# A change to a kernel

A Trainium2 kernel in raw Bass. Each change is traced through the code before it is run; then its result is given, and at the end why.

## The inputs

The reference program's inputs, by name, type and shape:

~~~text
x: float32 [6250, 128]
src: int32 [106250]
dst: int32 [106250]
edge_weight: float32 [106250]
L0_gnn_weight: float32 [256, 128]
L1_gnn_W1: float32 [257, 128]
L1_gnn_b1: float32 [128]
L1_gnn_W2: float32 [128, 128]
L1_gnn_b2: float32 [128]
L1_gnn_U1: float32 [256, 128]
L1_gnn_c1: float32 [128]
L1_gnn_U2: float32 [128, 128]
L1_gnn_c2: float32 [128]
L2_gnn_mlp_w1: float32 [256, 64]
L2_gnn_mlp_b1: float32 [64]
L2_gnn_mlp_w2: float32 [64, 1]
L2_gnn_mlp_b2: float32 [1]
L2_gnn_conv_w: float32 [128, 128]
L2_gnn_conv_b: float32 [128]
L3_gnn_Wq: float32 [128, 128]
L3_gnn_bq: float32 [128]
L3_gnn_Wk: float32 [128, 128]
L3_gnn_bk: float32 [128]
L3_gnn_Wv: float32 [128, 128]
L3_gnn_bv: float32 [128]
L3_gnn_Wskip: float32 [128, 128]
L3_gnn_bskip: float32 [128]
L3_gnn_Wbeta: float32 [384, 1]
~~~

## The kernel

This version passes the check below. Parts that the changes do not touch are left out, as marked.

~~~python
from contextlib import ExitStack
import concourse.bass as bass
from concourse import mybir
F32 = mybir.dt.float32
I32 = mybir.dt.int32
BF16 = mybir.dt.bfloat16
U8 = mybir.dt.uint8
ALU = mybir.AluOpType
ACT = mybir.ActivationFunctionType
AX = mybir.AxisListType.X
P = 128
N, E, D = 6250, 106250, 128
HID = 64
HEADS, HEAD = 4, 32
BT = 4
BE = BT * P
SLOTS = 4
DEEP = 8
KEPT = 3
SET_UP = 32
TILES = -(-E // (P * BT * SLOTS)) * BT * SLOTS
BATCHES = TILES // BT
EP = TILES * P
GT = SLOTS * BT
GE = GT * P
GROUPS = TILES // GT
NT = -(-N // P)
NP = NT * P
NB = -(-NT // BT)
NSLOTS = 3
COMBS = 7
# ... lines 32 to 36 left out
HIGH = NP // P
# ... lines 38 to 40 left out
def need(eng, sem, n):
    eng.wait_ge(sem, n + 1)
def room(eng, sem, n, depth):
    if isinstance(n, int) and n < depth:
        return
    eng.wait_ge(sem, n - depth + 1)
def landed(eng, sems, k, r, dmas=1):
    eng.wait_ge(sems[k], 16 * dmas * (r + 1))
def stored(eng, sems, k, r, dmas=1):
# ... lines 50 to 52 left out
def pipeline(eng, count, slots, stages, first=0):
    lag_max = max(lag for lag, _ in stages)
    head = -(-(lag_max + slots) // slots)
    base, rounds = first // slots, count // slots
    def step(r0, k0, peeled):
        for lag, f in stages:
            q = k0 - lag
            k, r = q % slots, r0 + q // slots
            n = r * slots + k
            if peeled and not first <= n < count:
                continue
            f(n, k, r)
    for s in range(first, min(base + head, rounds) * slots):
        step(s // slots, s % slots, True)
    if rounds > base + head:
        with eng.Fori(base + head, rounds) as i:
            for k0 in range(slots):
                step(i, k0, False)
    for s in range(max(rounds, 0) * slots, count + lag_max):
        step(s // slots, s % slots, True)
class Phase:
# ... lines 74 to 77 left out
    def sb(self, name, shape, dtype=F32):
        return self.ctx.enter_context(self.nc.sbuf_tensor(f"{self.name}_{name}", shape, dtype))
    def ps(self, name, shape=(P, BE), dtype=F32):
        return self.ctx.enter_context(self.nc.psum_tensor(f"{self.name}_{name}", list(shape), dtype))
    def sem(self, name):
        s = self.nc.alloc_semaphore(name=f"{self.name}_{name}")
        self.sems.append(s)
        return s
    def slot_sems(self, name, count):
        return [self.sem(f"{name}{k}") for k in range(count)]
# ... lines 88 to 93 left out
class Chain:
    def __init__(self, eng, sem, per=0):
        self.eng, self.sem, self.per, self.j, self.n = eng, sem, per, 0, 0
    def item(self, n):
        assert self.j in (0, self.per), (self.j, self.per)
        self.n, self.j = n, 0
    def __call__(self, ins):
# ... lines 101 to 106 stand in the diff
    return slice(t * P, (t + 1) * P)
def build(nc, d, out):
    with ExitStack() as ctx:
        def sb(name, shape, dtype=F32):
            return ctx.enter_context(nc.sbuf_tensor(name, shape, dtype))
# ... lines 112 to 114 left out
        g["ident"] = sb("ident", [P, P])
        g["ones"] = sb("ones", [1, P])
        g["src"] = sb("src", [P, TILES + SLOTS * BT], I32)
        g["x"] = sb("x", [P, NT, D])
        g["last"] = sb("last", [P, NT], I32)
        g["first"] = sb("first", [P, NT], I32)
# ... lines 121 to 128 left out
        g["follow"] = [sb("w_W1", [P, 2 * D]), sb("w_M1", [P, W2 + HID]), sb("w_Wkvq", [P, 3 * D])]
        g["skip_dot"] = sb("skip_dot", [P, NT])
# ... lines 131 to 150 left out
        g["head_of"] = sb("head_of", [P, -(-TILES // P)], I32)
# ... lines 152 to 155 left out
            g["xT"] = early.enter_context(nc.sbuf_tensor("xT_early", [P, NT * P], F32))
# ... lines 157 to 169 left out
        g["xT"] = sb("xT", [P, NT * P])
# ... lines 171 to 173 left out
class Setup:
    def __init__(self, ph, d, g):
        self.d, self.g = d, g
        self.dst = [ph.sb(f"dst{j}", [P, TILES], I32) for j in range(3)]
        self.far = [ph.sb(f"far{j}", [P, TILES], BF16) for j in range(2)]
        self.src, self.low = ph.sb("src", [P, TILES], I32), ph.sb("low", [P, TILES], BF16)
        self.low8 = ph.sb("low8", [P, TILES], U8)
        self.heads, self.tails = ph.sb("heads", [1, TILES], I32), ph.sb("tails", [1, TILES + 1], I32)
        self.opens = ph.sb("opens", [1, 2, TILES], BF16)
# ... lines 183 to 189 stand in the diff
        self.loads = [
            (w["W0x"][:, :], d["L0_gnn_weight"][0:D, :]), (w["W0a"][:, :], d["L0_gnn_weight"][D:2 * D, :]),
            (max_in[:, 0:D], d["L1_gnn_W1"][0:D, :]), (max_in[:, D:2 * D], d["L1_gnn_W1"][D:2 * D, :]),
# ... lines 193 to 207 left out
            (wide["b2"][:, :], line(d["L1_gnn_b2"]).to_broadcast([P, D])),
            (wide["conv_b"][:, :], line(d["L2_gnn_conv_b"]).to_broadcast([P, D])),
            (wide["bskip"][:, :], line(d["L3_gnn_bskip"]).to_broadcast([P, D])),
# ... lines 211 to 219 stand in the diff
        sp.dma_start(self.heads[:, :], d["dst_lane"][0:1, :]).then_inc(self.s_rim, 16)
        sp.dma_start(self.tails[:, 1:TILES + 1], d["dst_lane"][P - 1:P, :]).then_inc(self.s_rim, 16)
        sp.dma_start(self.tails[:, 0:1], d["dst"][0:1].rearrange("(a n) -> a n", a=1)).then_inc(self.s_rim, 16)
    def sync_rows(self, sp):
        g, d, chunk = self.g, self.d, lambda a: a.rearrange("(p i) -> p i", p=P)
# ... lines 225 to 247 stand in the diff
        for to, a in self.loads:
            act.dma_start(to, a).then_inc(self.s_w, 16)
        for n in range(NB):
# ... lines 251 to 266 stand in the diff
        gp.wait_ge(self.s_id, 1)
        gp.affine_select(out=ident[:, :], in_=ident[:, :], compare_op=ALU.not_equal, fill=1.0, base=0,
                         pattern=[[-1, P]], channel_multiplier=1).then_inc(self.s_id, 1)
    def vector_first(self, v):
        g, dst, far, half_i, halves, opens = self.g, self.dst, self.far, self.half_i, self.halves, self.opens
        link = Chain(v, self.s_link)
        v.memset(g["ones"][:, :], 1.0)
        v.wait_ge(self.s_dst, 64)
        v.tensor_tensor(g["same_c"][:, :], dst[1][:, :], dst[0][:, :], ALU.is_equal).then_inc(self.s_mask, 1)
        link(v.tensor_tensor(far[0][:, :], dst[1][:, :], dst[0][:, :], ALU.not_equal))
        v.tensor_scalar(far[0][:, :], far[0][:, :], FAR, None, ALU.mult).then_inc(self.s_mask, 1)
        link(v.tensor_tensor(far[1][:, :], dst[1][:, :], dst[2][:, :], ALU.not_equal))
        v.tensor_scalar(far[1][:, :], far[1][:, :], FAR, None, ALU.mult).then_inc(self.s_mask, 1)
        link(v.tensor_scalar(self.src[:, :], self.src[:, :], P - 1, None, ALU.bitwise_and))
        v.tensor_copy(self.low8[:, :], self.src[:, :])
        v.tensor_copy(self.low[:, :], self.src[:, :]).then_inc(self.s_mask, 1)
        link(v.tensor_scalar(half_i[0][:, :], dst[1][:, :], LO, None, ALU.arith_shift_right))
        v.tensor_copy(halves[0][:, :], half_i[0][:, :]).then_inc(self.s_mask, 1)
        link(v.tensor_scalar(half_i[1][:, :], dst[1][:, :], P - 1, None, ALU.bitwise_and))
        v.tensor_copy(halves[1][:, :], half_i[1][:, :]).then_inc(self.s_mask, 1)
        v.wait_ge(self.s_rim, 48)
        v.tensor_tensor(opens[:, 0, :], self.heads[:, :], self.tails[:, 0:TILES], ALU.not_equal)
        link(v.tensor_tensor(opens[:, 1, :], self.heads[:, :], self.tails[:, 1:TILES + 1], ALU.not_equal))
        link(v.tensor_scalar(opens[:, :, :], opens[:, :, :], FAR, None, ALU.mult))
        v.tensor_tensor(opens[:, 1, :], opens[:, 1, :], opens[:, 0, :], ALU.min).then_inc(self.s_open, 1)
# ... lines 292 to 298 left out
        self.before, self.base = ph.sb("rbefore", [RANK_ROWS, 1]), ph.sb("rbase", [RANK_ROWS, 2, RANK_TILES])
        self.base_i = ph.sb("rbase_i", [RANK_ROWS, 2, RANK_TILES], I32)
        self.local = ph.sb("rlocal", [P, TILES])
        self.batch_base, self.tile_off = ph.sb("rbatch_base", [1, BATCHES], I32), ph.sb("rtile_off", [1, TILES], I32)
        self.s_rows, self.s_link, self.s_cum, self.s_local, self.s_before, self.s_turned, self.s_lane, self.s_base, self.s_kept, self.s_line = (
            ph.sem(n) for n in ("rrows", "rlink", "rcum", "rlocal", "rbefore", "rturned", "rlane", "rbase", "rkept", "rline"))
    def sync_first(self, sp):
        rows_of = lambda a: a.rearrange("(p i) -> p i", p=RANK_ROWS)
        sp.dma_start(self.now[:, :], rows_of(self.d["dst"][1:1 + EP])).then_inc(self.s_rows, 16)
        sp.dma_start(self.prev[:, :], rows_of(self.d["dst"][0:EP])).then_inc(self.s_rows, 16)
# ... lines 309 to 311 left out
        sp.dma_start(self.g["tile_off"].rearrange("(p t) -> p t", p=RANK_ROWS), self.base_i[:, 1, :]).then_inc(self.s_kept, 16)
        sp.wait_ge(self.s_kept, 32)
        sp.dma_start(self.batch_base[:, :], self.g["batch_base"].unsqueeze(0)).then_inc(self.s_line, 16)
        sp.dma_start(self.tile_off[:, :], self.g["tile_off"].unsqueeze(0)).then_inc(self.s_line, 16)
    def tensor_first(self, pe, tri, s_tri, s_id, pR, p_before):
        pe.wait_ge(s_tri, 2)
        pe.wait_ge(self.s_cum, 1)
        pe.matmul(p_before[0:RANK_ROWS, 0:1], tri[0:RANK_ROWS, 0:RANK_ROWS], self.cum[:, RANK_TILES * P - 1:RANK_TILES * P], start=True, stop=True).then_inc(self.s_before, 1)
        pe.wait_ge(s_id, 2)
        pe.wait_ge(self.s_local, 1)
        for j in range(RANK_TILES):
            m = pe.transpose(pR[j // BT][:, j % BT * RANK_ROWS:(j % BT + 1) * RANK_ROWS], self.mark[:, cols(j)], self.g["ident"][0:RANK_ROWS, 0:RANK_ROWS])
        m.then_inc(self.s_turned, 1)
    def vector_first(self, v, pR, p_before):
        link = Chain(v, self.s_link)
# ... lines 327 to 337 left out
        own = batched(self.base[:, 0, :])
# ... lines 339 to 352 left out
        self.dst, self.work = (ph.sb(n, [P, TILES], I32) for n in ("dst", "dwork"))
        self.low, self.high = g["dlow"], g["dhigh"]
# ... lines 355 to 358 left out
        self.count = ph.sb("count", [P, HIGH])
        self.upto, self.before = ph.sb("upto", [HIGH, P]), ph.sb("before", [HIGH, 1])
# ... lines 361 to 380 left out
        gp.affine_select(out=self.tri[:, :], in_=self.tri[:, :], compare_op=ALU.is_gt, fill=0.0, base=0,
                         pattern=[[1, P]], channel_multiplier=-1).then_inc(self.s_tri, 1)
# ... lines 383 to 385 left out
    def sync_stage(self, sp):
        seed = self.g["seed"].rearrange("(p t) f -> p t f", p=P)
        def fill(n, k, r):
            if k % SLOTS == 0:
                stored(sp, self.s_fill, k // SLOTS, r)
                sp.dma_start(seed[:, bass.ds(n * BT, GT), :], self.zero[:, :].unsqueeze(1).to_broadcast([P, GT, D])).then_inc(self.s_fill[k // SLOTS], 16)
        return fill
# ... lines 393 to 429 left out
        def count(n, k, r):
            need(pe, self.s_hot, n)
            h = k % self.HOTS
            for t in range(self.HT):
                m = pe.matmul(self.p_count[:, 0:HIGH], self.hot_low[h][:, t, :], self.hot_high[h][:, t, :],
                              start=False, stop=False, skip_group_check=True)
            m.then_inc(self.s_hist, 1)
# ... lines 437 to 452 left out
        g, link = self.g, Chain(v, self.s_link)
# ... lines 454 to 479 left out
        link(v.tensor_copy(g["node_base"][:, :], self.base[:, :]))
# ... lines 481 to 501 left out
        link(v.tensor_copy(g["first"][:, :], a[:, :]))
def edge_buffers(ph, width, depth=DEEP):
    gath = [ph.sb(f"gath{k}", [P, BT, width]) for k in range(depth)]
    return gath, ph.slot_sems("gath", depth), ph.sem("go")
def gatherer(gp, g, table, gath, s_gath, s_go, s_free, pace, s_copied=None):
# ... lines 507 to 519 left out
                                  in_offset=bass.IndirectOffsetOnAxis(ap=g["src"][:, tile:tile + 1], axis=0)).then_inc(s_gath[k], 16)
# ... lines 521 to 526 left out
def edges_sum(nc, d, g):
    with Phase(nc, "L0") as ph:
        gath, s_gath, s_go = edge_buffers(ph, D)
        pick = [ph.sb(f"pick{k}", [P, BT, P]) for k in range(SLOTS)]
# ... lines 531 to 537 stand in the diff
        sums = g["sums"]
        turns = [half + j * 2 * DEEP for j in range(5)] + [BATCHES]
        stretches = [(turns[j], turns[j + 1], range(3 * j, min(3 * j + 3, NB))) for j in range(5)]
# ... lines 541 to 552 stand in the diff
        @block.gpsimd
        def _(gp):
            setup.pool_first(gp)
            beside.pool_before(gp)
            gp.wait_ge(setup.s_src, 16)
            gatherer(gp, g, d["x"], gath, s_gath, s_go, s_turn, [])
# ... lines 559 to 585 stand in the diff
        def _(v):
            row = beside.row[:, 0:P]
            def marks(n, k, r):
                room(v, s_turn, n, SLOTS)
                v.tensor_tensor(pick[k % SLOTS][:, :, :], row.unsqueeze(1).to_broadcast([P, BT, P]),
                                ranks.local[:, bass.ds(n * BT, BT)].unsqueeze(2).to_broadcast([P, BT, P]), ALU.is_equal).then_inc(s_pick, 1)
            def add(n, k, r):
                at = v.value_load(ranks.batch_base[0:1, bass.ds(n, 1)], min_val=0, max_val=NP - 1)
                need(v, s_turn, n)
                room(v, s_add, n, 1)
# ... lines 596 to 602 stand in the diff
            v.wait_ge(ranks.s_line, 32)
            pipeline(v, half, DEEP, [(0, marks), (0, beside.vector_stage(v)), (1, add)])
            beside.vector_after(v)
            for first, end, parts in stretches:
                for n in parts:
# ... lines 608 to 618 stand in the diff
        room(pe, s_back, n, 2)
        for t in range(BT):
            m = pe.transpose(pB[k % 2][:, cols(t)], acc[k][:, cols(t)], g["ident"][:, :])
        m.then_inc(s_ret, 1)
    return ret
def store_rows(eng, run, back, s_back, s_out):
    def store(n, k, r):
# ... lines 626 to 639 left out
        slot = lambda name, shape, dtype=F32: [ph.sb(f"{name}{k}", shape, dtype) for k in range(SLOTS)]
        mask, low = [ph.sb(f"mask{k}", [P, SLOTS * BE], U8) for k in range(DEEP // SLOTS)], [ph.sb(f"low{k}", [P, BE], BF16) for k in range(2)]
        sent, scaled, back = (slot(n, [P, BT, D]) for n in ("sent", "scaled", "back"))
        acc, hot_low, off_high = slot("acc", [P, BE]), slot("hotl", [P, BE], BF16), slot("offh", [P, BT, HIGH])
        scale, total = slot("scale", [P, BT]), slot("total", [P, BT])
        part = [ph.sb(f"part{k}", [P, BT, HIGH]) for k in range(2)]
        kept_low, lane, row, high = g["kept_low"], g["lane"], g["row"], g["high"]
        pT = [ph.ps(f"pT{k}") for k in range(2)]
        pB = [ph.ps(f"pB{k}") for k in range(2)]
        pL = [ph.ps(f"pL{k}") for k in range(2)]
        s_hotl, s_offh, s_look, s_part, s_scale, s_turn, s_scan, s_ret, s_back, s_sum, s_mgo, s_hotk, s_gated = (ph.sem(n) for n in
            ("hotl", "offh", "look", "part", "scale", "turn", "scan", "ret", "back", "sum", "mgo", "hotk", "gated"))
        s_sent, s_out = (ph.slot_sems(n, SLOTS) for n in ("sent", "out"))
        s_low = ph.slot_sems("low", DEEP // SLOTS)
        s_mask = ph.slot_sems("mask", DEEP // SLOTS)
        run = g["run"].rearrange("(p t) f -> p t f", p=P)
        table = g["sent"].rearrange("(p t) f -> p t f", p=P)
# ... lines 657 to 758 left out
        gath, s_gath, s_go = edge_buffers(ph, D)
        slot = lambda name, width=BE, dtype=F32: [ph.sb(f"{name}{k}", [P, width], dtype) for k in range(SLOTS)]
        weight = ph.sb("weight", [P, TILES])
        same, fresh = [ph.sb(f"same{k}", [P, GE], U8) for k in range(2)], slot("fresh", BE, BF16)
        far = ph.sb("far", [P, 1])
        seed, sent, dest, pre, hid, acc = (slot(n) for n in ("seed", "sent", "dest", "pre", "hid", "acc"))
        back = [ph.sb(f"back{k}", [P, BT, D]) for k in range(SLOTS)]
        pA = [ph.ps(f"pA{k}") for k in range(2)]
# ... lines 767 to 769 left out
        s_wt, s_sent, s_turn, s_turns, s_dest, s_pre, s_hid, s_msg, s_max, s_ret, s_back = (ph.sem(n) for n in
            ("wt", "sent", "turn", "turns", "dest", "pre", "hid", "msg", "max", "ret", "back"))
        s_seed, s_out = (ph.slot_sems(n, SLOTS) for n in ("seed", "out"))
        s_same = ph.slot_sems("same", 2)
        s_own, s_kept, s_mgo, s_far, s_fresh = (ph.sem(n) for n in ("own", "kept", "mgo", "far", "fresh"))
# ... lines 775 to 871 left out
        gath, s_gath, s_go = edge_buffers(ph, W2)
        slot = lambda name, width=BE, dtype=F32, p=HID: [ph.sb(f"{name}{k}", [p, width], dtype) for k in range(SLOTS)]
        same, seed = [ph.sb(f"same{k}", [HID, GE], U8) for k in range(2)], slot("seed", BT * HID, F32, P)
# ... lines 875 to 878 left out
        parts = [ph.sb(f"parts{k}", [P, GT, 3], BF16) for k in range(DEEP // SLOTS)]
# ... lines 880 to 883 left out
        pA = [ph.ps(f"pA{k}") for k in range(2)]
# ... lines 885 to 888 left out
        s_turn, s_turns, s_dest, s_pre, s_hid, s_dot, s_z, s_tgo, s_ew, s_iota, s_row, s_link, s_parts, s_hot, s_hist, s_deg, s_high, s_split = (
            ph.sem(n) for n in ("turn", "turns", "dest", "pre", "hid", "dot", "z", "tgo", "ew", "iota", "row", "link", "parts", "hot", "hist", "deg",
                                "high", "split"))
        s_same, s_seed = ph.slot_sems("same", 2), ph.slot_sems("seed", SLOTS)
# ... lines 893 to 935 left out
            def count(n, k, r):
                need(pe, s_hot, n)
                for t in range(BT):
                    m = pe.matmul(pH[:, 0:ONE], hot_low[k % SLOTS][:, t, :], hot_part[k % SLOTS][:, t, :, :].rearrange("p j h -> p (j h)"),
                                  start=False, stop=False, skip_group_check=True)
                m.then_inc(s_hist, 1)
# ... lines 942 to 953 left out
            v.tensor_scalar(work[:, :], g["src"][:, 0:TILES], LO, None, ALU.arith_shift_right).then_inc(s_prep, 1)
# ... lines 955 to 1026 left out
GROW = GT * HEADS
# ... lines 1028 to 1307 left out
def steps(count, slots, stages):
    for s in range(count + max(lag for lag, _ in stages)):
        for lag, f in stages:
            n = s - lag
            if 0 <= n < count:
                f(n, n % slots, n // slots)
def tiles_of(n):
    return range(n * BT, min((n + 1) * BT, NT))
def by_tile(table):
    return table.rearrange("(t p) f -> p t f", p=P)
def nodes(nc, g, layer, out):
# ... lines 1319 to 1321 left out
    table = g["run3"] if last_layer else g["run"]
    index = g["last3"] if last_layer else g["last"]
    with Phase(nc, f"N{layer}") as ph:
        if last_layer:
# ... lines 1326 to 1336 stand in the diff
    link(b)
    for t in range(m):
        b = v.bn_aggr(mv[k][:, t, :], st[k][:, t, :])
    b.then_inc(s_var, 1)
def inverse(v, n, m, k, link, mv, std, inv, off, s_std, s_inv):
    need(v, s_std, n)
    link(v.reciprocal(inv[k][:, 0:m], std[k][:, 0:m]))
    v.scalar_tensor_tensor(off[k][:, 0:m], mv[k][:, 0:m, 0], -1.0, inv[k][:, 0:m], ALU.mult, ALU.mult).then_inc(s_inv, 1)
def root_of(act, n, m, k, mv, std, eps, s_var, s_std):
    need(act, s_var, n)
    act.activation(std[k][:, 0:m], mv[k][:, 0:m, 1], ACT.Sqrt, bias=eps[:, 0:1]).then_inc(s_std, 1)
def normed(act, g, n, first, m, k, y, inv, off, s_inv, s_xn):
    need(act, s_inv, n)
    for t in range(m):
        a = act.activation(g["x"][:, first + t, :], y[k][:, t, :], ACT.Identity, bias=off[k][:, t:t + 1], scale=inv[k][:, t:t + 1])
    a.then_inc(s_xn, 1)
def nodes_on(nc, ph, g, layer, table, index):
    w, wide = g["w"], g["wide"]
    follow = g["follow"][layer]
    fw = follow.shape[1]
    cw = {0: 2 * D, 1: W2 + D, 2: 3 * D}[layer]
# ... lines 1358 to 1363 stand in the diff
    agg, y = slot("agg", [P, BT, D]), slot("y", [P, BT, D])
    comb = [ph.sb(f"comb{k}", [P, BT, cw]) for k in range(COMBS)]
    st, mv, std, inv, off = (slot(n, s) for n, s in (("st", [P, BT, 6]), ("mv", [P, BT, 2]), ("std", [P, BT]), ("inv", [P, BT]), ("off", [P, BT])))
    eps = ph.sb("eps", [P, 1])
# ... lines 1368 to 1374 stand in the diff
        part, base = (slot(n, [P, BT, D]) for n in ("part", "base"))
        square, weight = ph.sb("square", [P, NT]), ph.sb("weight", [P, NT])
        w_skip, junk = ph.sb("w_skip", [P, D]), ph.sb("junk", [P, BT, D])
    pA, pU, pX = (ph.ps(n) for n in ("pA", "pU", "pX"))
    pY = ph.ps("pY")
    pT = [ph.ps(f"pT{j}") for j in range(ring)]
# ... lines 1381 to 1416 stand in the diff
        def store(n, k, r):
            sp.wait_ge(s_comb, bank_at(n) + banks(n))
# ... lines 1419 to 1437 stand in the diff
            room(pe, s_aT, n, 1)
            for t in range(count(n)):
                m = pe.transpose(pA[:, cols(t)], agg[k][:, t, :], g["ident"][:, :])
            m.then_inc(s_turn, 1)
# ... lines 1442 to 1445 left out
        def result(n, k, r):
# ... lines 1447 to 1455 left out
                    m = pe.matmul(pY[:, cols(t)], uT[k][:, cols(t)], w["U2"][:, :], start=True, stop=True)
            m.then_inc(s_y, 1)
        def turn_new(n, k, r):
# ... lines 1459 to 1481 stand in the diff
    def _(v):
        link = Chain(v, s_link)
        v.memset(eps[:, :], EPS).then_inc(s_eps, 1)
        if cw > fw:
            for k in range(COMBS):
                v.memset(comb[k][:, :, fw:cw], 0.0).then_inc(s_pad, 1)
        if layer == 2:
            link(v.tensor_tensor(weight[:, :], g["dinv"][:, :], g["has"][:, :], ALU.mult))
            link(v.tensor_tensor(w_skip[:, :], wide["beta"][:, D:2 * D], wide["beta"][:, 2 * D:3 * D], ALU.subtract))
            v.tensor_tensor(square[:, :], g["dinv"][:, :], g["dinv"][:, :], ALU.mult).then_inc(s_eps, 1)
# ... lines 1492 to 1502 stand in the diff
                v.wait_ge(s_got[n], 16 * m)
                room(v, s_turn, n, NSLOTS)
                mine, sums = got[:, span(n), :], agg[k][:, 0:m, :]
                link(v.tensor_tensor(sums, mine, tiled(wide["b2"][:, :], m), ALU.add))
                v.tensor_tensor(sums, sums, over(g["has"][:, span(n)], m), ALU.mult).then_inc(s_agg, 1)
                v.tensor_tensor(g["x"][:, span(n), :], g["x"][:, span(n), :], tiled(wide["c2"][:, :], m), ALU.add).then_inc(s_plus, 1)
# ... lines 1509 to 1513 left out
        def gather_up(n, k, r):
            m = count(n)
            mine = y[k][:, 0:m, :]
            if layer < 2:
                if layer == 1:
                    need(v, s_plus, n)
                need(v, s_y, n)
                room(v, s_xn, n, NSLOTS)
                if layer == 1:
# ... lines 1523 to 1529 stand in the diff
                need(v, s_part, n)
# ... lines 1531 to 1544 stand in the diff
                v.wait_ge(s_scat[k], scattered(n - COMBS))
                v.wait_ge(s_tout[k], 16 * outs * (n // COMBS))
            for j in range(banks(n)):
                v.wait_ge(s_tab, bank_at(n) + j + 1)
                v.tensor_tensor(comb[k][:, j, 0:fw], pT[j][:, 0:fw], wide["kvq"][:, :], ALU.add).then_inc(s_comb, 1)
        def keep_root(n, k, r):
            need(v, s_root, n)
            m = count(n)
            v.tensor_tensor(own_rows[:, span(n), :], (pA, pU)[n % 2][:, 0:m * P].rearrange("p (t f) -> p t f", t=m), tiled(wide["bskip"][:, :], m),
# ... lines 1554 to 1563 stand in the diff
    def _(act):
        def copy_agg(n, k, r):
            need(act, s_turn, n)
            room(act, s_u if layer == 1 else s_y, n, NSLOTS)
            act.activation(aT[k][:, 0:count(n) * P], pA[:, 0:count(n) * P], ACT.Copy).then_inc(s_aT, 1)
# ... lines 1569 to 1571 left out
            act.activation(uT[k][:, 0:count(n) * P], u[k][:, 0:count(n) * P], ACT.Relu).then_inc(s_uT, 1)
        def own(n, k, r):
# ... lines 1574 to 1585 stand in the diff
        def keep_tables(n, k, r):
            k = n % COMBS
            if n >= COMBS:
# ... lines 1589 to 1602 stand in the diff
    RUNS, MOST = len(OUT_RUNS) - 1, 8
    slot = lambda name, shape: [ph.sb(f"{name}{k}", shape) for k in range(BT)]
    got = ph.sb("got", [P, NT, W3])
    sums, y, inv_den = slot("sums", [P, MOST, D]), slot("y", [P, MOST, D]), slot("inv_den", [P, MOST, HEADS])
    st, mv = slot("st", [P, MOST, 6]), slot("mv", [P, MOST, 2])
    std, inv, off, dot, beta, rest = (slot(n, [P, MOST]) for n in ("std", "inv", "off", "dot", "beta", "rest"))
    eps, junk, w_out = ph.sb("eps", [P, 1]), ph.sb("junk", [P, MOST, D]), ph.sb("w_out", [P, D])
# ... lines 1610 to 1734 left out
~~~

## The check

Each version is built for the chip and then run in the instruction-level simulator with its race detector on. The run must end, and the outputs must be finite and agree with the reference within bounds. A version can fail by a data race, a semaphore race, a deadlock, NaN or inf, wrong values, a read of memory that it has not written, or a refusal by the build. The simulator fills memory that was never written with NaN and refuses most reads of bytes that still belong to an earlier tile. The race detector takes semaphore waits and drains, with what follows from them, as order. Queue order serves between TensorE's matmuls and transposes, except in the row-tile case below; on another engine it does not order a compute instruction's write after an earlier compute instruction's read, whatever the distance. It also counts as data races, when nothing orders them, two engines on one PSUM bank and 32-partition quadrant, reads included; two matmuls from different row tiles of one tiling mode into one bank and quadrant; and two Pool instructions in which different Q7 cores both read or both write the same 16 partitions, the cores being counted from each operand's start partition. A wait on an engine's compute instruction covers its earlier compute instructions. Most reads of SBUF or PSUM bytes last written under another tensor's name are refused, padding included.

## Change 1, to the kernel above

~~~diff
--- before.py
+++ after.py
@@ -101,6 +101,8 @@
         self.j += 1
         ins.then_inc(self.sem, 1)
         self.eng.wait_ge(self.sem, self.n * self.per + self.j)
+def values(nc, eng, line, most):
+    return nc.values_load_multi_w_load_instructions(line, engines=[eng.engine], min_val=0, max_val=most)[1]
 def rows(tile):
     return tile.rearrange("p a b -> p (a b)")
 def cols(t):
@@ -183,7 +185,7 @@
         self.half_i = [ph.sb(f"half_i{j}", [P, TILES], I32) for j in range(2)]
         self.halves = [ph.sb(f"half{j}", [P, TILES], BF16) for j in range(2)]
         (self.s_src, self.s_dst, self.s_w, self.s_x, self.s_same, self.s_id, self.s_mask, self.s_tp, self.s_tc, self.s_link,
-         self.s_rim, self.s_open) = (ph.sem(n) for n in ("src", "dst", "w", "x", "same", "id", "mask", "tp", "tc", "slink", "rim", "open"))
+         self.s_rim, self.s_open, self.s_marks) = (ph.sem(n) for n in ("src", "dst", "w", "x", "same", "id", "mask", "tp", "tc", "slink", "rim", "open", "marks"))
         w, wide = g["w"], g["wide"]
         max_in, gate_in, att_in = g["follow"]
         line = lambda a: a.rearrange("(a n) -> a n", a=1)
@@ -211,9 +213,10 @@
             (wide["m2"][:, :], line(d["L2_gnn_mlp_b2"]).to_broadcast([P, 1]))]
         self.loads += [(wide["beta"][:, j * D:(j + 1) * D],
                         d["L3_gnn_Wbeta"][j * D:(j + 1) * D, :].rearrange("n a -> a n").to_broadcast([P, D])) for j in range(3)]
+    def sync_src(self, sp):
+        sp.dma_start(self.g["src"][:, :], self.d["src"]).then_inc(self.s_src, 16)
     def sync_first(self, sp):
         d, chunk = self.d, lambda a: a.rearrange("(p i) -> p i", p=P)
-        sp.dma_start(self.g["src"][:, :], d["src"]).then_inc(self.s_src, 16)
         for j in range(3):
             sp.dma_start(self.dst[j][:, :], chunk(d["dst"][j:j + EP])).then_inc(self.s_dst, 16)
         sp.dma_start(self.src[:, :], chunk(d["src_row"])).then_inc(self.s_dst, 16)
@@ -225,23 +228,24 @@
         sp.wait_ge(self.s_mask, 1)
         sp.dma_start(chunk(g["same8"]), g["same_c"][:, :]).then_inc(self.s_same, 16)
         sp.wait_ge(self.s_mask, 2)
-        sp.dma_start(chunk(g["fresh"]), self.far[0][:, :]).then_inc(self.s_w, 16)
+        sp.dma_start(chunk(g["fresh"]), self.far[0][:, :]).then_inc(self.s_marks, 16)
         sp.wait_ge(self.s_mask, 3)
-        sp.dma_start(chunk(g["ends"]), self.far[1][:, :]).then_inc(self.s_w, 16)
+        sp.dma_start(chunk(g["ends"]), self.far[1][:, :]).then_inc(self.s_marks, 16)
         sp.wait_ge(self.s_mask, 4)
-        sp.dma_start(chunk(g["low"]), self.low[:, :]).then_inc(self.s_w, 16)
-        sp.dma_start(chunk(g["low8"]), self.low8[:, :]).then_inc(self.s_w, 16)
+        sp.dma_start(chunk(g["low"]), self.low[:, :]).then_inc(self.s_marks, 16)
+        sp.dma_start(chunk(g["low8"]), self.low8[:, :]).then_inc(self.s_marks, 16)
         for j in range(2):
             sp.wait_ge(self.s_mask, 5 + j)
-            sp.dma_start(chunk(g["dst2"][j, :]), self.halves[j][:, :]).then_inc(self.s_w, 16)
+            sp.dma_start(chunk(g["dst2"][j, :]), self.halves[j][:, :]).then_inc(self.s_marks, 16)
         sp.wait_ge(self.s_open, 1)
-        sp.dma_start(g["open"].rearrange("(a j) t -> a j t", a=1), self.opens[:, :, :]).then_inc(self.s_w, 16)
+        sp.dma_start(g["open"].rearrange("(a j) t -> a j t", a=1), self.opens[:, :, :]).then_inc(self.s_marks, 16)
         whole = TILES // P
-        sp.dma_start(g["head_of"][:, 0:whole], d["dst_lane"][0:1, 0:whole * P].rearrange("a (c p) -> p (a c)", p=P), allow_slow_non_contiguous=True).then_inc(self.s_w, 16)
-        sp.dma_start(g["head_of"][0:TILES - whole * P, whole:whole + 1], d["dst_lane"][0:1, whole * P:TILES].rearrange("a p -> p a"), allow_slow_non_contiguous=True).then_inc(self.s_w, 16)
+        sp.dma_start(g["head_of"][:, 0:whole], d["dst_lane"][0:1, 0:whole * P].rearrange("a (c p) -> p (a c)", p=P), allow_slow_non_contiguous=True).then_inc(self.s_marks, 16)
+        sp.dma_start(g["head_of"][0:TILES - whole * P, whole:whole + 1], d["dst_lane"][0:1, whole * P:TILES].rearrange("a p -> p a"), allow_slow_non_contiguous=True).then_inc(self.s_marks, 16)
         sp.wait_ge(self.s_same, 16)
     def sync_last(self, sp):
-        sp.wait_ge(self.s_w, 16 * (len(self.loads) + 9))
+        sp.wait_ge(self.s_w, 16 * len(self.loads))
+        sp.wait_ge(self.s_marks, 16 * 9)
     def scalar_first(self, act, pX):
         d, g = self.d, self.g
         act.dma_start(g["x"][:, :, :], by_tile(d["x"])).then_inc(self.s_x, 16)
@@ -251,16 +255,13 @@
             need(act, self.s_tp, n)
             m = len(tiles_of(n)) * P
             act.activation(g["xT"][:, n * BE:n * BE + m], pX[n % 2][:, 0:m], ACT.Copy).then_inc(self.s_tc, 1)
-    def tensor_first(self, pe, pX):
+    def turn_x(self, pe, pX, n):
         g = self.g
-        pe.wait_ge(self.s_id, 2)
         pe.wait_ge(self.s_x, 16)
-        for n in range(NB):
-            room(pe, self.s_tc, n, 2)
-            for t in tiles_of(n):
-                m = pe.transpose(pX[n % 2][:, cols(t - n * BT)], g["x"][:, t, :], g["ident"][:, :])
-            m.then_inc(self.s_tp, 1)
-        pe.wait_ge(self.s_tc, NB)
+        room(pe, self.s_tc, n, 2)
+        for t in tiles_of(n):
+            m = pe.transpose(pX[n % 2][:, cols(t - n * BT)], g["x"][:, t, :], g["ident"][:, :])
+        m.then_inc(self.s_tp, 1)
     def pool_first(self, gp):
         ident = self.g["ident"]
         gp.memset(ident[:, :], 0.0).then_inc(self.s_id, 1)
@@ -531,7 +532,7 @@
         pW = [ph.ps(f"pW{k}") for k in range(2)]
         pR = [ph.ps(f"pR{k}") for k in range(2)]
         s_turn, s_pick, s_add, s_zero = (ph.sem(n) for n in ("turn", "pick", "add", "cleared"))
-        pX = [ph.ps("pX"), pW[1]]
+        pX = ph.ps("pX")
         setup, beside, ranks = Setup(ph, d, g), NodeEdges(ph, d, g), Ranks(ph, d, g)
         half = beside.STEPS
         s_own, s_added = ph.sem("own"), ph.sem("added")
@@ -541,12 +542,13 @@
         block = ph.block()
         @block.sync
         def _(sp):
-            setup.sync_first(sp)
+            setup.sync_src(sp)
             ranks.sync_first(sp)
             beside.sync_before(sp)
+            setup.sync_first(sp)
             ranks.sync_lines(sp)
+            pipeline(sp, BATCHES, DEEP, [(0, beside.sync_stage(sp))])
             setup.sync_rows(sp)
-            pipeline(sp, BATCHES, DEEP, [(0, beside.sync_stage(sp))])
             beside.sync_after(sp)
             beside.all_filled(sp)
             setup.sync_last(sp)
@@ -559,27 +561,29 @@
         @block.tensor
         def _(pe):
             ranks.tensor_first(pe, beside.tri, beside.s_tri, setup.s_id, pR, pW[0])
-            setup.tensor_first(pe, pX)
             def into_ranks(n, k, r):
                 need(pe, s_pick, n)
                 room(pe, s_add, n, 2)
                 pe.matmul(pW[k % 2][:, :], beside.nought[:, :], nought_row, start=True, stop=False, skip_group_check=True)
+                at = values(nc, pe, ranks.tile_off[0:1, bass.ds(n * BT, BT)], BE - P)
                 landed(pe, s_gath, k, r, BT)
                 for t in range(BT):
-                    at = pe.value_load(ranks.tile_off[0:1, bass.ds(n * BT + t, 1)], min_val=0, max_val=BE - P) if t else 0
-                    m = pe.matmul(pW[k % 2][:, bass.ds(at, P)], gath[k][:, t, :], pick[k % SLOTS][:, t, :], start=False, stop=t == BT - 1, skip_group_check=True)
+                    m = pe.matmul(pW[k % 2][:, bass.ds(at[t], P)], gath[k][:, t, :], pick[k % SLOTS][:, t, :], start=False, stop=t == BT - 1, skip_group_check=True)
                 m.then_inc(s_turn, 1)
             nought_row = beside.nought[:, 0:1].to_broadcast([P, BE])
             beside.tensor_before(pe)
             pe.wait_ge(ranks.s_line, 32)
             pipeline(pe, half, DEEP, [(0, into_ranks), (1, beside.tensor_stage(pe))])
             beside.tensor_after(pe)
-            pe.wait_ge(setup.s_w, 16 * (len(setup.loads) + 9))
+            pe.wait_ge(setup.s_w, 16 * len(setup.loads))
             for first, end, parts in stretches:
                 for n in parts:
+                    setup.turn_x(pe, pR, n)
+                for n in parts:
+                    need(pe, setup.s_tc, n)
                     room(pe, s_added, n, 1)
                     for t in tiles_of(n):
-                        m = pe.matmul(pX[0][:, cols(t - n * BT)], g["xT"][:, cols(t)], g["w"]["W0x"][:, :], start=True, stop=True)
+                        m = pe.matmul(pX[:, cols(t - n * BT)], g["xT"][:, cols(t)], g["w"]["W0x"][:, :], start=True, stop=True)
                     m.then_inc(s_own, 1)
                 pipeline(pe, end, DEEP, [(0, into_ranks)], first=first)
         @block.vector
@@ -596,7 +600,6 @@
                 here = sums[:, bass.ds(at, BE)]
                 v.tensor_tensor(here, here, pW[k % 2][:, :], ALU.add).then_inc(s_add, 1)
             ranks.vector_first(v, pR, pW[0])
-            setup.vector_first(v)
             v.memset(sums[:, :], 0.0).then_inc(s_zero, 1)
             beside.vector_before(v)
             v.wait_ge(s_zero, 1)
@@ -608,11 +611,13 @@
                     need(v, s_own, n)
                     m = len(tiles_of(n))
                     mine = g["x"][:, n * BT:n * BT + m, :]
-                    v.tensor_tensor(mine, pX[0][:, 0:m * P].rearrange("p (t f) -> p t f", t=m), mine, ALU.add).then_inc(s_added, 1)
+                    v.tensor_tensor(mine, pX[:, 0:m * P].rearrange("p (t f) -> p t f", t=m), mine, ALU.add).then_inc(s_added, 1)
                 pipeline(v, end, DEEP, [(0, marks), (1, add)], first=first)
+                if first == half:
+                    setup.vector_first(v)
         @block.scalar
         def _(act):
-            setup.scalar_first(act, pX)
+            setup.scalar_first(act, pR)
 def turn_back(pe, g, acc, pB, s_acc, s_back, s_ret):
     def ret(n, k, r):
         need(pe, s_acc, n)
@@ -1326,11 +1331,6 @@
             nodes_out(nc, ph, g, out, table, index)
         else:
             nodes_on(nc, ph, g, layer, table, index)
-def fetch_rows(gp, index, table, got, s_got, s_go):
-    for n in range(NB):
-        for tile in tiles_of(n):
-            gp.indirect_dma_start(out=got[:, tile, :], out_offset=None, in_=table,
-                                  in_offset=bass.IndirectOffsetOnAxis(ap=index[:, tile:tile + 1], axis=0)).then_inc(s_got[n], 16)
 def centred(v, m, k, link, y, st, mv, s_var):
     for t in range(m):
         b = v.bn_stats(st[k][:, t, :], y[k][:, t, :])
@@ -1358,6 +1358,7 @@
     seed_at = {0: D, 1: W2, 2: 2 * D}[layer]
     to, tw = {0: (g["tab"], D), 1: (g["tab_h"], W2), 2: (g["tab_kv"], 2 * D)}[layer]
     per = BE // fw
+    RUNS = len(NODE_RUNS) - 1
     ring = BT // per
     slot = lambda name, shape, dtype=F32: [ph.sb(f"{name}{k}", shape, dtype) for k in range(NSLOTS)]
     got = ph.sb("got", [P, NT, D]) if layer else None
@@ -1368,7 +1369,7 @@
     if layer < 2:
         aT = slot("aT", [P, BE])
     if layer == 0:
-        win, s_win = slot("win", [P, BT, P]), ph.sem("win")
+        win, s_win = ph.sb("win", [P, NT, P]), ph.slot_sems("win", RUNS)
     if layer == 1:
         uT, u = slot("uT", [P, BE]), slot("u", [P, BE])
     if layer == 2:
@@ -1381,36 +1382,40 @@
     (s_go, s_gz, s_agg, s_turn, s_aT, s_u, s_uT, s_y, s_sum, s_var, s_std, s_inv, s_xn, s_turnx, s_xnT, s_tab, s_comb, s_link, s_eps, s_part,
      s_pad, s_cgo, s_pre, s_plus, s_root, s_kept) = (ph.sem(n) for n in ("go", "gz", "agg", "turn", "aT", "u", "uT", "y", "sum", "var", "std", "inv", "xn", "turnx", "xnT", "tab",
                                          "comb", "link", "eps", "part", "pad", "cgo", "pre", "plus", "root", "kept"))
-    s_got = ph.slot_sems("got", NB)
-    s_own = ph.slot_sems("own", NB if layer == 2 else 0)
+    s_got = ph.slot_sems("got", RUNS)
+    s_own = ph.slot_sems("own", RUNS if layer == 2 else 0)
     s_scat, s_tout = (ph.slot_sems(n, COMBS) for n in ("scat", "tout"))
     block = ph.block()
     own_rows = g["xT"].rearrange("p (t f) -> p t f", f=D)
-    banks = lambda n: -(-len(tiles_of(n)) // per)
-    bank_at = lambda n: n * ring
+    tiles = lambda n: range(NODE_RUNS[n], NODE_RUNS[n + 1])
+    head = lambda n: NODE_RUNS[n]
+    count = lambda n: NODE_RUNS[n + 1] - NODE_RUNS[n]
+    banks = lambda n: -(-count(n) // per)
+    bank_at = lambda n: sum(banks(q) for q in range(n))
     outs = 2 if layer == 2 else 1
-    span = lambda n: slice(n * BT, n * BT + len(tiles_of(n)))
-    flat = lambda n: slice(n * BE, n * BE + len(tiles_of(n)) * P)
-    count = lambda n: len(tiles_of(n))
+    span = lambda n: slice(head(n), head(n) + count(n))
+    flat = lambda n: slice(head(n) * P, (head(n) + count(n)) * P)
     over = lambda a, m: a.unsqueeze(2).to_broadcast([P, m, D])
     tiled = lambda a, m: a.unsqueeze(1).to_broadcast([P, m, D])
     def scattered(n):
         return 16 * sum(count(q) for q in range(n % COMBS, n + 1, COMBS))
     @block.gpsimd
     def _(gp):
-        if layer:
-            fetch_rows(gp, index, table, got, s_got, s_go)
+        for n in range(RUNS if layer else 0):
+            for tile in tiles(n):
+                gp.indirect_dma_start(out=got[:, tile, :], out_offset=None, in_=table,
+                                      in_offset=bass.IndirectOffsetOnAxis(ap=index[:, tile:tile + 1], axis=0)).then_inc(s_got[n], 16)
         def scatter(n, k, r):
             gp.wait_ge(s_comb, bank_at(n) + banks(n))
             gp.sem_inc(s_gz, 1)
-            for tile in tiles_of(n):
+            for tile in tiles(n):
                 gp.indirect_dma_start(out=g["seed"], out_offset=bass.IndirectOffsetOnAxis(ap=g["first"][:, tile:tile + 1], axis=0),
-                                      in_=comb[k][:, tile - n * BT, seed_at:seed_at + D], in_offset=None, bounds_check=EP - 1,
+                                      in_=comb[k][:, tile - head(n), seed_at:seed_at + D], in_offset=None, bounds_check=EP - 1,
                                       oob_is_err=False).then_inc(s_scat[k], 16)
         if cw > fw:
             gp.wait_ge(s_pad, COMBS)
-        steps(NB, COMBS, [(0, scatter)])
-        for n in range(NB - COMBS, NB):
+        steps(RUNS, COMBS, [(0, scatter)])
+        for n in range(RUNS - COMBS, RUNS):
             gp.wait_ge(s_scat[n % COMBS], scattered(n))
     @block.sync
     def _(sp):
@@ -1419,19 +1424,24 @@
             sp.dma_start(by_tile(to)[:, span(n), :], comb[k][:, 0:count(n), 0:tw]).then_inc(s_tout[k], 16)
             if layer == 2:
                 sp.dma_start(by_tile(g["tab_q"])[:, span(n), :], comb[k][:, 0:count(n), seed_at:seed_at + D]).then_inc(s_tout[k], 16)
+        if layer == 0:
+            for n in range(RUNS):
+                at = values(nc, sp, g["node_base"][0:1, span(n)], NP - 1)
+                for j, tile in enumerate(tiles(n)):
+                    sp.dma_start(win[:, tile, :], g["sums"][:, bass.ds(at[j], P)]).then_inc(s_win[n], 16)
         if layer == 2:
-            for n in range(NB):
+            for n in range(RUNS):
                 sp.dma_start(own_rows[:, span(n), :], by_tile(g["tab_h"])[:, span(n), HID:W2]).then_inc(s_own[n], 16)
-        steps(NB, COMBS, [(0, store)])
-        for n in range(NB - COMBS, NB):
+        steps(RUNS, COMBS, [(0, store)])
+        for n in range(RUNS - COMBS, RUNS):
             sp.wait_ge(s_tout[n % COMBS], 16 * outs * (n // COMBS + 1))
     @block.tensor
     def _(pe):
         def rank_rows(n, k, r):
-            need(pe, s_win, n)
+            pe.wait_ge(s_win[n], 16 * count(n))
             room(pe, s_aT, n, 1)
             for t in range(count(n)):
-                m = pe.matmul(pA[:, cols(t)], win[k][:, t, :], w["W0a"][:, :], start=True, stop=True)
+                m = pe.matmul(pA[:, cols(t)], win[:, head(n) + t, :], w["W0a"][:, :], start=True, stop=True)
             m.then_inc(s_turn, 1)
         def turn_agg(n, k, r):
             need(pe, s_agg, n)
@@ -1459,23 +1469,24 @@
             need(pe, s_xn, n)
             room(pe, s_xnT, n, 1)
             for t in range(count(n)):
-                m = pe.transpose(pX[:, cols(t)], g["x"][:, n * BT + t, :], g["ident"][:, :])
+                m = pe.transpose(pX[:, cols(t)], g["x"][:, head(n) + t, :], g["ident"][:, :])
             m.then_inc(s_turnx, 1)
         def tables(n, k, r):
             need(pe, s_xnT, n)
             for j in range(banks(n)):
-                if n >= 1:
-                    pe.wait_ge(s_comb, bank_at(n - 1) + j + 1)
+                before = [bank_at(q) + j + 1 for q in range(n) if banks(q) > j]
+                if before:
+                    pe.wait_ge(s_comb, before[-1])
                 for t in range(j * per, min((j + 1) * per, count(n))):
                     first = (t - j * per) * fw
-                    m = pe.matmul(pT[j][:, first:first + fw], g["xT"][:, cols(n * BT + t)], follow[:, :], start=True, stop=True)
+                    m = pe.matmul(pT[j][:, first:first + fw], g["xT"][:, cols(head(n) + t)], follow[:, :], start=True, stop=True)
                 m.then_inc(s_tab, 1)
         def root_rows(n, k, r):
             room(pe, s_kept, n, 2)
             for t in range(count(n)):
-                m = pe.matmul((pA, pU)[n % 2][:, cols(t)], g["xT"][:, cols(n * BT + t)], w["Wskip"][:, :], start=True, stop=True)
+                m = pe.matmul((pA, pU)[n % 2][:, cols(t)], g["xT"][:, cols(head(n) + t)], w["Wskip"][:, :], start=True, stop=True)
             m.then_inc(s_root, 1)
-        steps(NB, NSLOTS, {0: [(0, rank_rows), (4, turn_new), (1, result), (5, tables)],
+        steps(RUNS, NSLOTS, {0: [(0, rank_rows), (4, turn_new), (1, result), (5, tables)],
                            1: [(5, tables), (0, turn_agg), (4, turn_new), (0, hidden), (1, result)],
                            2: [(3, turn_new), (4, tables), (7, root_rows)]}[layer])
     @block.vector
@@ -1492,11 +1503,6 @@
         def prep(n, k, r):
             m = count(n)
             if layer == 0:
-                room(v, s_turn, n, NSLOTS)
-                for t in range(m):
-                    at = v.value_load(g["node_base"][0:1, n * BT + t:n * BT + t + 1], min_val=0, max_val=NP - 1)
-                    ins = v.tensor_copy(win[k][:, t, :], g["sums"][:, bass.ds(at, P)])
-                ins.then_inc(s_win, 1)
                 room(v, s_y, n, NSLOTS)
                 v.tensor_scalar(rows(agg[k][:, 0:m, :]), g["place"][:, flat(n)], g["lane1"][:, 0:1], None, ALU.is_equal).then_inc(s_agg, 1)
             else:
@@ -1523,7 +1529,7 @@
                     ins = v.tensor_tensor(mine, pY[:, 0:m * P].rearrange("p (t f) -> p t f", t=m), g["x"][:, span(n), :], ALU.add)
                 else:
                     for t in range(m):
-                        tile = n * BT + t
+                        tile = head(n) + t
                         ins = v.scalar_tensor_tensor(y[k][:, t, :], pY[:, cols(t)], g["mean"][:, tile:tile + 1], g["x"][:, tile, :], ALU.mult, ALU.add)
             else:
                 room(v, s_xn, n, NSLOTS)
@@ -1531,14 +1537,14 @@
                 link(v.tensor_tensor(base[k][:, 0:m, :], g["x"][:, span(n), :], part[k][:, 0:m, :], ALU.add))
                 v.wait_ge(s_got[n], 16 * m)
                 for t in range(m):
-                    tile = n * BT + t
+                    tile = head(n) + t
                     ins = v.scalar_tensor_tensor(y[k][:, t, :], got[:, tile, :], weight[:, tile:tile + 1], base[k][:, t, :], ALU.mult, ALU.add)
             ins.then_inc(s_sum, 1)
             need(v, s_sum, n)
-            centred(v, len(tiles_of(n)), k, link, y, st, mv, s_var)
+            centred(v, count(n), k, link, y, st, mv, s_var)
             need(v, s_var, n)
         def turned(n, k, r):
-            inverse(v, n, len(tiles_of(n)), k, link, mv, std, inv, off, s_std, s_inv)
+            inverse(v, n, count(n), k, link, mv, std, inv, off, s_std, s_inv)
         def keep_biased(n, k, r):
             k = n % COMBS
             if n >= COMBS:
@@ -1554,10 +1560,10 @@
                             ALU.add).then_inc(s_kept, 1)
         def skip_share(n, k, r):
             need(v, s_kept, n)
-            for t in tiles_of(n):
-                ins = v.tensor_tensor_reduce(junk[:, t - n * BT, :], own_rows[:, t, :], w_skip[:, :], 1.0, 0.0, ALU.mult, ALU.add, g["skip_dot"][:, t:t + 1])
+            for t in tiles(n):
+                ins = v.tensor_tensor_reduce(junk[:, t - head(n), :], own_rows[:, t, :], w_skip[:, :], 1.0, 0.0, ALU.mult, ALU.add, g["skip_dot"][:, t:t + 1])
             link(ins)
-        steps(NB, NSLOTS, {0: [(0, prep), (2, gather_up), (3, turned)],
+        steps(RUNS, NSLOTS, {0: [(0, prep), (2, gather_up), (3, turned)],
                            1: [(0, prep), (2, gather_up), (3, turned), (0, add_own)],
                            2: [(1, gather_up), (2, turned), (4, keep_biased), (8, keep_root), (8, skip_share)]}[layer])
     @block.scalar
@@ -1574,12 +1580,12 @@
             act.wait_ge(s_own[n], 16)
             room(act, s_sum, n, NSLOTS)
             for t in range(count(n)):
-                a = act.activation(part[k][:, t, :], own_rows[:, n * BT + t, :], ACT.Copy, scale=square[:, n * BT + t:n * BT + t + 1])
+                a = act.activation(part[k][:, t, :], own_rows[:, head(n) + t, :], ACT.Copy, scale=square[:, head(n) + t:head(n) + t + 1])
             a.then_inc(s_part, 1)
         def root(n, k, r):
-            root_of(act, n, len(tiles_of(n)), k, mv, std, eps, s_var, s_std)
+            root_of(act, n, count(n), k, mv, std, eps, s_var, s_std)
         def norm(n, k, r):
-            normed(act, g, n, n * BT, len(tiles_of(n)), k, y, inv, off, s_inv, s_xn)
+            normed(act, g, n, head(n), count(n), k, y, inv, off, s_inv, s_xn)
         def copy_new(n, k, r):
             need(act, s_turnx, n)
             act.activation(g["xT"][:, flat(n)], pX[:, 0:count(n) * P], ACT.Copy).then_inc(s_xnT, 1)
@@ -1589,14 +1595,15 @@
                 act.wait_ge(s_scat[k], scattered(n - COMBS))
                 act.wait_ge(s_tout[k], 16 * outs * (n // COMBS))
             for j in range(banks(n)):
-                act.wait_ge(s_tab, sum(banks(q) for q in range(n)) + j + 1)
+                act.wait_ge(s_tab, bank_at(n) + j + 1)
                 m = min(per, count(n) - j * per)
                 made = pT[j][:, 0:m * fw].rearrange("p (t f) -> p t f", f=fw)
                 act.activation(comb[k][:, j * per:j * per + m, 0:fw], made, ACT.Copy).then_inc(s_comb, 1)
         act.wait_ge(s_eps, 2 if layer == 2 else 1)
-        steps(NB, NSLOTS, {0: [(0, copy_agg), (5, keep_tables), (4, copy_new), (2, root), (3, norm)],
+        steps(RUNS, NSLOTS, {0: [(0, copy_agg), (5, keep_tables), (4, copy_new), (2, root), (3, norm)],
                            1: [(0, copy_agg), (5, keep_tables), (4, copy_new), (0, relu), (2, root), (3, norm)],
                            2: [(0, own), (3, copy_new), (1, root), (2, norm)]}[layer])
+NODE_RUNS = [0, 1, 2, *range(4, NT, BT), NT]
 OUT_RUNS = [0, 4, *range(12, NT - 12, 8), NT - 7, NT - 3, NT]
 def nodes_out(nc, ph, g, out, table, index):
     wide = g["wide"]
~~~

### Trace

**Step 1. Hunks in order.**
- `values`: a new helper that loads several registers on one engine.
- `Setup`: new semaphore `s_marks`. `sync_src` is split from `sync_first`. Nine stores move from `s_w` to `s_marks`. `tensor_first` becomes `turn_x(pe, pX, n)`.
- `edges_sum`: `pX` is one bank, and the x transposes go to `pR`. The sync order changes. Four offsets come from `values`. `turn_x` runs inside the stretches. `setup.vector_first` moves behind the first stretch.
- `fetch_rows` is removed and its loop moves inline.
- `nodes_on`: runs come from `NODE_RUNS` instead of batches of four. `win` becomes `[P, NT, P]` filled by SP DMAs, with one semaphore per run. `head`, `count`, `bank_at`, `span` and `flat` are redefined.

**Step 2. Does the split of `s_w` still count right?** The stores on `s_marks` are fresh, ends, low, low8, two halves, open and two `head_of`, which makes 9. `sp.wait_ge(self.s_marks, 16 * 9)` matches. `s_w` now takes only `for to, a in self.loads`, and PE waits `16 * len(setup.loads)`, which is the full total. No wait is partial.

**Step 3. Is `pR` free when `turn_x` writes it?** `ranks.tensor_first` transposes `mark` into `pR`, and Vector reads it in `ranks.vector_first`. PE reaches `turn_x` only after `half` trips of `into_ranks`, each with `need(pe, s_pick, n)`. The `marks` instruction that raises `s_pick` follows `ranks.vector_first` on Vector, and a wait on it covers the earlier reads. That closes Vector against PE. ScalarE then reads `pR[n % 2]`: n=0 and n=1 pass `room`, n=2 waits `s_tc >= 1`, and n=12 (the last, one tile) waits `s_tc >= 11`. ScalarE waits `s_tp >= n + 1`. The identity was awaited by `pe.wait_ge(s_id, 2)` in `ranks.tensor_first`, and x by `s_x`.

**Step 4. Can x be overwritten before it is transposed?** Vector adds into `g["x"]` for n after `need(v, s_own, n)`. The PE matmul behind `s_own` comes after `need(pe, setup.s_tc, n)`, so the transpose of n is finished. Parts are 0–2, 3–5, 6–8, 9–11 and 12, so all 13 batches are covered. `room(pe, s_added, n, 1)` guards the single `pX` bank: n=1 waits `s_added >= 1`.

**Step 5. `into_ranks` offsets.** `values(...)` reads `tile_off[0:1, n*4 : n*4+4]` after `pe.wait_ge(ranks.s_line, 32)`, so both line loads have landed. The first tile's offset was the literal 0; it now comes from memory. The name and the batch base suggest an offset within the batch, so 0 for tile 0, but the computing lines are left out. The bound `BE - P` keeps a 128-column write in the bank.

**Step 6. Can the moved `setup.vector_first` hang?** Vector waits there for `s_dst >= 64` (four DMAs) and `s_rim >= 48` (three), all issued by `setup.sync_first`, which precedes `ranks.sync_lines` on SP. `sync_lines` depends on `ranks.vector_first`, which Vector runs first. The fill pipeline shown waits only for its own `s_fill` stores. SP then sits in `sync_rows` on `s_mask >= 1` until Vector has done the stretch beginning at `half`. That stretch needs PE, gathers, ScalarE and weights, none of which the printed lines tie to SP's later instructions.

One dependency remains: `beside.sync_after` now stands behind `sync_rows`, and Vector runs `beside.vector_after` before `setup.vector_first`. If `vector_after` or `tensor_after` waited on a DMA in `sync_after`, the three would form a cycle. Those bodies are left out, so this stays a risk and not a finding.

**Step 7. Readers of what `vector_first` writes.** `far`, `low`, `low8`, `halves` and `opens` are read by the `sync_rows` stores behind `s_mask` and `s_open`; `same_c` likewise, and `sync_rows` ends with `s_same`. `g["ones"]` is now set later; no printed line reads it in this phase, and left-out lines could. It is not counted as a fault.

**Step 8. Run arithmetic.** NT is 49, so `NODE_RUNS` is 0, 1, 2, 4, 8, …, 48, 49: 15 runs, with counts 1, 1, 2, eleven of 4, then 1, which sum to 49. No run exceeds BT, so `[P, BT, ...]` slots and 512-column banks hold. Indices by `n * BT` in the printed body became `head(n)`. The lines left out of `result` cannot be checked.

**Step 9. Bank counts.** Layer 0: `fw` 256, `per` 2, banks 1, 1, 1, 2, … . For n=3, j=1 the list `before` is empty, and it is the first use of `pT[1]`. For n=4, j=1, `before[-1]` is `bank_at(3) + 2` = 5, the copy of run 3's second bank. For n=14, j=0 it waits for run 13's first copy. Layer 2: `per` 1, banks equal the count; n=2, j=1 is again a first use, and n=3, j=1 waits run 2's copy, `bank_at(2)+2` = 4. `s_tab` and `s_comb` rise once per bank in run order, so `bank_at(n) + j + 1` names the right one, and `scatter` and `store` wait `bank_at(n) + banks(n)`.

**Step 10. `comb` reuse.** Slots are `n % 7`. For n=7, the wait is `scattered(0)` = 16 and `s_tout` 16·outs. For n=14, `scattered(7)` = 16·(1+4) = 80 and 32·outs. At the end runs 8–14 name each slot once: run 14 waits `scattered(14)` = 96 and 48·outs; run 13 waits 32·outs. All are totals.

**Step 11. `win` through SP.** Each tile is copied by `sp.dma_start(win[:, tile, :], g["sums"][:, bass.ds(at[j], P)])`, and PE waits `16 * count(n)` on the run's own semaphore. The DMA page of the Trainium skill says only the full increment means landed; run 3 waits 64 for four DMAs. Each tile has its own bytes, so no reuse guard is needed and removing `room(v, s_turn, n, NSLOTS)` loses nothing. `node_base` and `sums` are written by Vector in the earlier phase, and no printed Vector line in `nodes_on` writes them. SBUF to SBUF is legal for a plain SP DMA.

Space: `win` grows from 6 KiB to 24.5 KiB per partition; the total cannot be formed from the printed lines. Layer 0 has no `got`, which in layers 1 and 2 takes 24.5 KiB.

**Step 12. SP order and other rows.** In layer 0 the 49 loads wait on nothing inside the phase, so the later `store` waits cannot block them. In layer 2, `own` waits `s_own[n] >= 16`, one DMA per run. `copy_new` overwrites the same rows only after `s_part`, the sums and the turn, a chain of semaphores for the same n.

**Step 13. Weighing.** No printed line shows a fault. The riskiest new access is PE's read of `win`, closed by `pe.wait_ge(s_win[n], 16 * count(n))`. The residual risks are a cycle through `beside.sync_after`, an early reader of `g["ones"]`, and space. The forecast is that the version passes, with deadlock as the nearest alternative.

Verdict before the run: it passes the check (chance of passing: 66 in 100).

### Result

The version passed the check. It also gave the right result on a Trainium2 chip.

## Why change 1 passed

A near version deadlocked:

~~~text
DeadlockException: Deadlock detected!
simulate(): machine quiescent with 22 timeline(s) still parked — deadlock:
  core 0 I-102: parked on SemWait { wait: SyncWait { sync_type: semaphore, id: 119, ant_name: Some("L0_mask"), wait_mode: sem_ge_imm, wait_value: Some(1), wait_reg: None }, receive_overhead_ns: 0 }
  core 0 I-10762: parked on SemWait { wait: SyncWait { sync_type: semaphore, id: 154, ant_name: Some("L0_own"), wait_mode: sem_ge_imm, wait_value: Some(1), wait_reg: None }, receive_overhead_ns: 7 }
[cut]
~~~

From that version to this one (the hunks that bear on the fault; one other is left out):

~~~diff
--- before.py
+++ after.py
@@ -229,21 +229,22 @@
         sp.dma_start(chunk(g["same8"]), g["same_c"][:, :]).then_inc(self.s_same, 16)
         sp.wait_ge(self.s_mask, 2)
-        sp.dma_start(chunk(g["fresh"]), self.far[0][:, :]).then_inc(self.s_w, 16)
+        sp.dma_start(chunk(g["fresh"]), self.far[0][:, :]).then_inc(self.s_marks, 16)
         sp.wait_ge(self.s_mask, 3)
-        sp.dma_start(chunk(g["ends"]), self.far[1][:, :]).then_inc(self.s_w, 16)
+        sp.dma_start(chunk(g["ends"]), self.far[1][:, :]).then_inc(self.s_marks, 16)
         sp.wait_ge(self.s_mask, 4)
-        sp.dma_start(chunk(g["low"]), self.low[:, :]).then_inc(self.s_w, 16)
-        sp.dma_start(chunk(g["low8"]), self.low8[:, :]).then_inc(self.s_w, 16)
+        sp.dma_start(chunk(g["low"]), self.low[:, :]).then_inc(self.s_marks, 16)
+        sp.dma_start(chunk(g["low8"]), self.low8[:, :]).then_inc(self.s_marks, 16)
         for j in range(2):
             sp.wait_ge(self.s_mask, 5 + j)
-            sp.dma_start(chunk(g["dst2"][j, :]), self.halves[j][:, :]).then_inc(self.s_w, 16)
+            sp.dma_start(chunk(g["dst2"][j, :]), self.halves[j][:, :]).then_inc(self.s_marks, 16)
         sp.wait_ge(self.s_open, 1)
-        sp.dma_start(g["open"].rearrange("(a j) t -> a j t", a=1), self.opens[:, :, :]).then_inc(self.s_w, 16)
+        sp.dma_start(g["open"].rearrange("(a j) t -> a j t", a=1), self.opens[:, :, :]).then_inc(self.s_marks, 16)
         whole = TILES // P
-        sp.dma_start(g["head_of"][:, 0:whole], d["dst_lane"][0:1, 0:whole * P].rearrange("a (c p) -> p (a c)", p=P), allow_slow_non_contiguous=True).then_inc(self.s_w, 16)
-        sp.dma_start(g["head_of"][0:TILES - whole * P, whole:whole + 1], d["dst_lane"][0:1, whole * P:TILES].rearrange("a p -> p a"), allow_slow_non_contiguous=True).then_inc(self.s_w, 16)
+        sp.dma_start(g["head_of"][:, 0:whole], d["dst_lane"][0:1, 0:whole * P].rearrange("a (c p) -> p (a c)", p=P), allow_slow_non_contiguous=True).then_inc(self.s_marks, 16)
+        sp.dma_start(g["head_of"][0:TILES - whole * P, whole:whole + 1], d["dst_lane"][0:1, whole * P:TILES].rearrange("a p -> p a"), allow_slow_non_contiguous=True).then_inc(self.s_marks, 16)
         sp.wait_ge(self.s_same, 16)
     def sync_last(self, sp):
-        sp.wait_ge(self.s_w, 16 * (len(self.loads) + 9))
+        sp.wait_ge(self.s_w, 16 * len(self.loads))
+        sp.wait_ge(self.s_marks, 16 * 9)
     def scalar_first(self, act, pX):
         d, g = self.d, self.g
@@ -575,5 +576,5 @@
             pipeline(pe, half, DEEP, [(0, into_ranks), (1, beside.tensor_stage(pe))])
             beside.tensor_after(pe)
-            pe.wait_ge(setup.s_w, 16 * (len(setup.loads) + 9))
+            pe.wait_ge(setup.s_w, 16 * len(setup.loads))
             for first, end, parts in stretches:
                 for n in parts:
~~~

The riskiest move puts `setup.vector_first(v)` behind the stretch that starts at `half`. SP's `sync_rows` begins with `sp.wait_ge(self.s_mask, 1)`, and only `vector_first` raises `s_mask`. PE must therefore enter that stretch without needing anything SP does later. The line that ensures it is `pe.wait_ge(setup.s_w, 16 * len(setup.loads))`: the ScalarE-issued loads alone fill `s_w`, because the nine SP DMAs in `sync_rows` now raise `s_marks`.

In the near version those nine DMAs raised `s_w`, and PE waited for `16 * (len(setup.loads) + 9)`. The message shows I-102 parked on `L0_mask` at 1, which is SP's first wait in `sync_rows`, and I-10762 parked on `L0_own` at 1, likely Vector's `need(v, s_own, n)` for n=0. The cut message does not show PE's wait. By the code the ring is: SP waits for Vector's `s_mask`, Vector for PE's `s_own`, PE for SP's stores on `s_w`.

In the kernel before the change, the same PE wait was safe because `setup.vector_first(v)` ran before the stretches. The deciding rule comes from the code: a wait's total must not include increments that lie behind the waiter's own later work.

The trace in hindsight. The forecast was right. Steps 2 and 6 decided it, but only in part: step 2 counted the split as complete, and step 6 found the stretch free of SP's later instructions without naming PE's `s_w` wait as the link that the split cuts. Step 13 named the `win` read as riskiest; the near version broke at `s_w`.

Step 6 is false in "`beside.sync_after` now stands behind `sync_rows`": it stood behind it before as well. What is new is that `vector_first` follows `beside.vector_after`. Steps 1 and 2 also call all nine DMAs on `s_marks` stores: seven are, and the two `head_of` ones load into SBUF; the count of nine holds.

Steps 5, 6, 7, 8 and 11 left doubts on lines left out. The pass settles, for this check, the feared cycle through `sync_after`, an early read of `g["ones"]`, the indices in `result` and the space for `win`; the chip run also gave the right result.

To carry over. When an engine's producing work moves behind a phase, list for every wait inside that phase all increments its total includes, and check that none depends on the moved work. A shared semaphore that counts both loads and later stores can close a cycle.
